# A change to a kernel

A Trainium2 kernel in raw Bass. Each change is traced through the code before it is run; then its result is given, and at the end why.

## The inputs

From the reference program:

~~~python
kernel_name = 'mk_seq_postln_d1_jaxref_r8_7ab0b0'
_drawn_inputs = setup_inputs
def setup_inputs(seed: int=0):
    np.random.seed(seed)
    _w = jnp.asarray
    def _L0_attn_setup():
        import jax, jax.numpy as jnp
        import numpy as np
        import math
        HIDDEN = 128
        HEADS = 16
        HEAD = HIDDEN // HEADS
        B, N = (2, 256)
        NEG_INF = -10000.0
        key = jax.random.key(seed)
        k1, k2, k3, k4, k5 = jax.random.split(key, 5)
        s = 1.0 / math.sqrt(HIDDEN)
        return {'encodings': jax.random.normal(k1, (B, N, HIDDEN), dtype=jnp.float32), 'attn_w': jax.random.uniform(k2, (3 * HIDDEN, HIDDEN), minval=-s, maxval=s, dtype=jnp.float32), 'attn_b': jax.random.uniform(k3, (3 * HIDDEN,), minval=-s, maxval=s, dtype=jnp.float32), 'out_w': jax.random.uniform(k4, (HIDDEN, HIDDEN), minval=-s, maxval=s, dtype=jnp.float32), 'out_b': jax.random.uniform(k5, (HIDDEN,), minval=-s, maxval=s, dtype=jnp.float32)}
    _L0_attn_in = _L0_attn_setup()
    def _L0_ffn_setup():
        import jax, jax.numpy as jnp
        import numpy as np
        INT8_MAX = 127.0
        def _absmax_scale(x, axes):
            amax = jnp.max(jnp.abs(x), axis=axes, keepdims=True)
            return jnp.maximum(amax, 1e-12) / INT8_MAX
        key = jax.random.key(seed)
        k1, k2 = jax.random.split(key)
        lhs = jax.random.normal(k1, (4, 1024, 128), dtype=jnp.float32)
        rhs = jax.random.normal(k2, (128, 128), dtype=jnp.float32)
        return {'lhs': lhs, 'rhs': rhs}
    _L0_ffn_in = _L0_ffn_setup()
    _d = {'L0_attn_encodings': _L0_attn_in['encodings'], 'L0_attn_attn_w': _L0_attn_in['attn_w'], 'L0_attn_attn_b': _L0_attn_in['attn_b'], 'L0_attn_out_w': _L0_attn_in['out_w'], 'L0_attn_out_b': _L0_attn_in['out_b'], 'L0_ffn_rhs': _L0_ffn_in['rhs']}
    _x0 = _d['L0_attn_encodings']
    _d['L0_attn_encodings'] = jax.random.normal(jax.random.fold_in(jax.random.key(seed), 1), (16, 256, 128), dtype=_x0.dtype)
    del _x0
    return _d
def setup_inputs(seed=0):
    import zlib
    import numpy as np
    out = dict(_drawn_inputs(seed))
    spreads = {}
    factors = {}
    for name, (base, spread) in spreads.items():
        noise = np.random.default_rng([zlib.crc32(name.encode()), seed]).standard_normal(out[name].shape)
        drawn = base * np.exp(spread * noise) if base else spread * noise
        out[name] = jnp.asarray(drawn.astype(out[name].dtype))
    for name, factor in factors.items():
        out[name] = (out[name] * factor).astype(out[name].dtype)
    return out
~~~

## The kernel

This version passes the check below. Parts that the changes do not touch are left out, as marked.

~~~python
import concourse.bass as bass
from concourse import mybir
from contextlib import ExitStack
F32 = mybir.dt.float32
BF16 = mybir.dt.bfloat16
ACT = mybir.ActivationFunctionType
ALU = mybir.AluOpType
AX = mybir.AxisListType
NBATCH, TOK, DIM = 16, 256, 128
HEADS, HD = 16, 8
PAIRS = HEADS // 2
TILES = TOK // 128
KB = 64
PARTS = 3
Q_PART = (1, 0, 0, 2, 1, 0)
K_PART = (0, 0, 1, 0, 1, 2)
PART_SLOTS = (2, 1, 0, 0, 0, 0, 1, 2)
RUNS = ((1, 0), (4, 5))
assert all(PART_SLOTS[RUNS[w][r // 3] + r % 3] == part[r] for w, part in enumerate((Q_PART, K_PART)) for r in range(6))
NPROD = len(Q_PART)
ROWS = HD * NPROD
SHIFT_ROW = 124
DEPTH = SHIFT_ROW + 4
WARM = 10
QK_RING, XT_RING, RING = 4, 4, 3
SCALE = float(HD) ** -0.5
MASKED = -1e30
MAGIC = 12582912.0
INT8_MAX = 127.0
EPS = 1e-5
UNITS = [(b * KB, 4 * g + o, n) for g in range(2)
         for b, n in ((0, 2), (1, 2), (2, 4), (3, 4)) for o in range(0, 4, n)]
NU = len(UNITS)
HALF = NU // 2
PV_GROUPS = [(0, 1), (2, 3), (4,), (5,), (6, 7), (8, 9), (10,), (11,)]
NPV = len(PV_GROUPS)
PV_OF_UNIT = {u: n for n, us in enumerate(PV_GROUPS) for u in us}
MAX_BANKS, EXP_BANKS = 2, 3
def real(b):
    return 0 <= b < NBATCH
def phases(phase, before={}):
    for b in range(-3, NBATCH + 3):
        if b in before:
            before[b]()
        phase(b)
def max_unit(b, u):
    return (b + 1, u + HALF) if u < HALF else (b + 2, u - HALF)
def build_program(nc, x, xt, wqkv_t, bqkv, wo_t, bo, rhs_t, out):
    ctx = ExitStack()
    with ctx:
        def sb(name, shape, dt=F32):
            return ctx.enter_context(nc.sbuf_tensor(name, shape, dt))
        def ps(name, shape, dt=F32):
            return ctx.enter_context(nc.psum_tensor(name, shape, dt))
        def sem(name):
            return ctx.enter_context(nc.semaphore(name))
# ... lines 57 to 73 left out
        minus_half = sb("minus_half", [128, TILES])
        warm = sb("warm", [128, 512], BF16)
        table_taken = sb("table_taken", [128, 1])
        ones_b = sb("ones_b", [2, TOK], BF16)
        x_in = [sb(f"x_in{i}", [128, TILES, DIM]) for i in range(RING)]
        xt_in = [sb(f"xt_in{i}", [128, TOK]) for i in range(XT_RING)]
        qk_f = sb("qk_f", [128, 2, TOK])
        qk_rest = sb("qk_rest", [128, 2, TOK])
        qk_parts = sb("qk_parts", [128, len(PART_SLOTS), TOK], BF16)
        part = [qk_parts[:, 2 - n:6 + n:3 + 2 * n, :] for n in range(PARTS)]
        first_again = qk_parts[:, 3:5, :]
        q_move = [sb(f"q_move{i}", [128, PAIRS, TOK], BF16) for i in range(QK_RING)]
        k_stat = [sb(f"k_stat{i}", [128, PAIRS, 2, TOK], BF16) for i in range(QK_RING)]
        v_stat = [sb(f"v_stat{i}", [128, 4, PAIRS, 32]) for i in range(RING)]
# ... lines 88 to 107 left out
        image = [[nc.dram_tensor(f"image{w}{i}", (128, NPROD, TOK), BF16, kind="Internal").ap()
# ... lines 109 to 118 left out
        pool_setup = sem("pool_setup")
        dve_setup = sem("dve_setup")
        pe_setup = sem("pe_setup")
        rows_set = sem("rows_set")
        warm_zeroed = sem("warm_zeroed")
        warmed = sem("warmed")
        ones_loaded = sem("ones_loaded")
        x_loaded = [sem(f"x_loaded{i}") for i in range(RING)]
        xt_loaded = [sem(f"xt_loaded{i}") for i in range(XT_RING)]
        image_written = [sem(f"image_written{i}") for i in range(QK_RING)]
# ... lines 129 to 143 left out
        shift_made = signal("shift_made", 3)
        qk_proj = signal("qk_proj")
        qk_out = signal("qk_out", 4)
        qk_split = signal("qk_split", 4)
# ... lines 148 to 151 left out
        normed = signal("normed", 2)
# ... lines 153 to 156 left out
        y_made = signal("y_made", 5)
        rstd_made = signal("rstd_made", 4)
# ... lines 159 to 169 left out
        def wait(eng, sig, b, n=None):
            if real(b):
                eng.wait_ge(sig[1], per[sig[0]] * b + (per[sig[0]] if n is None else n))
        def wait_ring(eng, sems, b, each, n=1):
            if real(b):
                eng.wait_ge(sems[b % len(sems)], 16 * (each * (b // len(sems)) + n))
        def tiles_of(bank, u):
            key, _, n = UNITS[u]
            e = TOK - key
            return bank[:, 0:n * e].rearrange("k (p q) -> k p q", q=e)
        POOL_FIRST = 8 + 2 + (QK_RING - 1) + (QK_RING - 2)
        POOL_SETUP = POOL_FIRST + 3 * RING
        DVE_SETUP = 10
        block = ctx.enter_context(nc.Block())
        @block.sync
        def _(sp):
            sp.dma_start(xt_in[0][:, :], xt[0]).then_inc(xt_loaded[0], 16)
            sp.dma_start(wqkv[:, :, :], wqkv_t).then_inc(w_in, 16)
            sp.dma_start(bias[:, :], bqkv).then_inc(bias_in, 16)
            sp.dma_start(wo[:, :], wo_t).then_inc(wo_in, 16)
            sp.dma_start(bo_all[:, :], bo.rearrange("(a n) -> a n", a=1).to_broadcast([128, DIM])).then_inc(wo_in, 16)
            sp.dma_start(rhst[:, :], rhs_t).then_inc(rhs_in, 16)
            sp.dma_start(xt_in[1][:, :], xt[1]).then_inc(xt_loaded[1], 16)
            def load_xt(b):
                if not real(b) or b < 2:
                    return
                wait(sp, v_proj, b - XT_RING)
                sp.dma_start(xt_in[b % XT_RING][:, :], xt[b]).then_inc(xt_loaded[b % XT_RING], 16)
            def load_x(b):
                if not real(b):
                    return
                wait(sp, xb_made, b - RING)
                sp.dma_start(x_in[b % RING][:, :, :],
                             x[b].rearrange("(t p) d -> p t d", p=128)).then_inc(x_loaded[b % RING], 16)
            def write_image(b, half):
                if not real(b):
                    return
                wait(sp, qk_split, b, 3 + half)
                if half == 0:
                    wait_ring(sp, qk_loaded, b - QK_RING, 4, 4)
                for w in range(2):
                    at = RUNS[w][half]
                    sp.dma_start(image[w][b % QK_RING][:, 3 * half:3 * half + 3, :],
                                 qk_parts[:, at:at + 3, :]).then_inc(image_written[b % QK_RING], 16)
            def read_image(b):
                if not real(b):
                    return
                wait_ring(sp, image_written, b, 4, 4)
                wait(sp, exp_scores, b - QK_RING)
                slot = b % QK_RING
                for s in range(2):
                    rows = slice(s * ROWS, (s + 1) * ROWS)
                    q = image[0][slot].rearrange("(p s i) r q -> s (i r) p q", s=2, i=HD)
                    k = image[1][slot].rearrange("(p s i) r q -> s (i r) p q", s=2, i=HD)
                    sp.dma_start(q_move[slot][rows, :, :], q[s]).then_inc(qk_loaded[slot], 16)
                    sp.dma_start(k_stat[slot][rows, :, s, :], k[s]).then_inc(qk_loaded[slot], 16)
            def load_shift(b):
                if not real(b):
                    return
                wait(sp, shift_made, b)
                wait(sp, exp_scores, b - QK_RING)
                for part in range(2):
                    row = SHIFT_ROW + 2 * part
                    sp.dma_start(q_move[b % QK_RING][row:row + 2, :, :].rearrange("s p (c q) -> s (p c) q", q=32),
                                 shift[:, part, :]).then_inc(shift_loaded, 16)
            def store(b):
                if not real(b):
                    return
                wait(sp, o_made, b)
                sp.dma_start(out[b].rearrange("(t p) d -> p t d", p=128), o[:, :, :]).then_inc(stored, 16)
            def rows_stand():
                sp.wait_ge(rows_set, 3)
                load_ones((0, 1))
                sp.wait_ge(pool_setup, 1)
            def last_rows_stand():
                sp.wait_ge(pool_setup, POOL_FIRST)
                load_ones(range(2, QK_RING))
            def load_ones(slots):
                for i in slots:
                    for s in range(2):
                        for row in (SHIFT_ROW + s, SHIFT_ROW + 2 + s):
                            sp.dma_start(k_stat[i][row:row + 1, :, s, :],
                                         ones_b[0:1, :].unsqueeze(1).to_broadcast([1, PAIRS, TOK])).then_inc(ones_loaded, 16)
            def phase(b):
                load_xt(b + 4)
                load_x(b)
                write_image(b + 3, 0)
                store(b - 3)
                write_image(b + 3, 1)
                load_shift(b + 1)
                read_image(b + 3)
            phases(phase, {-3: rows_stand, -2: last_rows_stand})
            sp.wait_ge(stored, 16 * NBATCH)
        @block.gpsimd
        def _(pool):
            done = [0]
            def step(ins):
                done[0] += 1
                ins.then_inc(pool_setup, 1)
                pool.wait_ge(pool_setup, done[0])
            step(pool.memset(q_move[0][:, :, :].bitcast(F32), 0.0))
            step(pool.memset(ident[:, :], 0.0))
# ... lines 272 to 279 left out
                m = causal[64 * half:64 * half + 64, :]
                step(pool.affine_select(out=m, in_=m, compare_op=ALU.is_gt, fill=0.0,
                                        base=0, pattern=[[-1, KB]], channel_multiplier=1))
            for i in range(1, QK_RING):
                step(pool.memset(q_move[i][:, :, :].bitcast(F32), 0.0))
            for i in range(2, QK_RING):
                step(pool.memset(k_stat[i][:, :, :, :].bitcast(F32), 0.0))
            assert done[0] == POOL_FIRST, done[0]
            def rest_of_setup():
                for i in range(RING):
                    step(pool.memset(v_stat[i][:, :, :, :], 0.0))
                for i in range(RING):
                    step(pool.memset(v_stat[i][0:64, :, :, HD:HD + 1], 1.0))
                    step(pool.memset(v_stat[i][64:128, :, :, 16 + HD:16 + HD + 1], 1.0))
                assert done[0] == POOL_SETUP, done[0]
            def split(b, last):
                if not real(b) or b == 0:
                    return
                if not last:
                    wait(pool, qk_out, b)
                    pool.tensor_tensor(qk_rest[:, :, :], qk_f[:, :, :], part[0],
                                       ALU.subtract).then_inc(qk_split[1], 1)
                else:
                    wait(pool, qk_split, b, 3)
                    pool.tensor_tensor(part[2], qk_rest[:, :, :], part[1],
                                       ALU.subtract).then_inc(qk_split[1], 1)
            def add_bias(b):
                if not real(b):
                    return
                wait_ring(pool, x_loaded, b, 1)
                wait(pool, y_made, b - 1, 1)
                pool.tensor_tensor(xb[:, :, :], x_in[b % RING][:, :, :],
                                   bo_sum[:, :].unsqueeze(1).to_broadcast([128, TILES, DIM]),
                                   ALU.add).then_inc(xb_made[1], 1)
            def norm_factors(b, n, have, made):
                if not real(b):
                    return
                t, m = rstd[n], moments[n]
                wait(pool, have, b)
                pool.tensor_scalar(t[:, 0, :], m[:, :, 1], EPS, 1.0, ALU.add, ALU.mult).then_inc(made[1], 1)
                wait(pool, made, b, 1)
                pool.tensor_tensor(t[:, 0, :], t[:, 0, :], minus_half[:, :], ALU.pow).then_inc(made[1], 1)
                wait(pool, made, b, 2)
                pool.tensor_tensor(t[:, 1, :], m[:, :, 0], t[:, 0, :], ALU.mult).then_inc(made[1], 1)
                wait(pool, made, b, 3)
                pool.tensor_scalar(t[:, 1, :], t[:, 1, :], -1.0, 0.0, ALU.mult, ALU.add).then_inc(made[1], 1)
            def add_residual(b):
                if not real(b):
                    return
                wait(pool, ffn_scaled, b)
                wait(pool, o_made, b - 1)
                pool.tensor_tensor(r[:, :, :], ffn[:, :, :], z[b % RING][:, :, :], ALU.add).then_inc(r_made[1], 1)
            def sum_stands():
                pool.wait_ge(dve_setup, DVE_SETUP)
            def phase(b):
                add_residual(b - 3)
                split(b + 3, False)
                norm_factors(b - 3, 1, r_stats, rstd2_made)
                split(b + 3, True)
                add_bias(b - 1)
                norm_factors(b - 1, 0, y_made, rstd_made)
            phases(phase, {-2: rest_of_setup, 1: sum_stands})
        @block.scalar
        def _(act):
            def exponentials(b, u):
                if not real(b):
                    return
                key, p0, n = UNITS[u]
                cols = n * (TOK - key)
                wait(act, pv_done, b - 1, PV_OF_UNIT[u] + 1)
                wait(act, exp_scores, b, u + 1)
                act.activation(probs[u][:, 0:cols], exp_bank[u % EXP_BANKS][:, 0:cols], ACT.Exp,
                               scale=SCALE).then_inc(exp_done[1], 1)
            def qk_from_psum(b, w):
                if not real(b):
                    return
                if w == 0:
                    wait(act, qk_proj, b)
                    wait(act, qk_split, b - 1)
                    wait_ring(act, image_written, b - 1, 4, 4)
                src = bank_b[:, w * TOK:(w + 1) * TOK]
                for dst in (part[0][:, w, :], qk_f[:, w, :]):
                    if w == 1:
                        src = bank_b[:, TOK:2 * TOK].rearrange("c (b k) -> c b k", b=4)
                        dst = dst.rearrange("c (k b) -> c b k", b=4)
                    act.activation(dst, src, ACT.Identity, bias=bias[:, w:w + 1]).then_inc(qk_out[1], 1)
            def v_from_psum(b):
                if not real(b):
                    return
                wait(act, v_proj, b)
                wait(act, pv_done, b - RING)
                for s in range(2):
                    half = slice(64 * s, 64 * s + 64)
                    src = bank_a[half, 0:TOK].rearrange("k (b p i) -> k b p i", b=4, i=HD)
                    act.activation(v_stat[b % RING][half, :, :, 16 * s:16 * s + HD], src, ACT.Copy).then_inc(v_out[1], 1)
            def pv_from_psum(b):
                if not real(b):
                    return
                wait(act, pv_done, b)
                wait(act, pv_turned, b - 1)
                act.activation(heads_t[:, :, :], pv_bank[:, :, :], ACT.Copy).then_inc(pv_out[1], 1)
# ... lines 381 to 386 left out
            def norm1(b):
                if not real(b):
                    return
                wait(act, rstd_made, b)
                for t in range(TILES):
                    act.activation(z[b % RING][:, t, :], y[:, t, :], ACT.Identity, bias=rstd[0][:, 1, t:t + 1],
                                   scale=rstd[0][:, 0, t:t + 1]).then_inc(z_made[1], 1)
            def round_z(b):
                if not real(b):
                    return
                wait(act, zscale_made, b)
                wait(act, zq_turned, b - 1)
                for t in range(TILES):
                    act.activation(zq[:, t, :], z[b % RING][:, t, :], ACT.Copy, bias=MAGIC,
                                   scale=zscale[:, 2, t:t + 1]).then_inc(zq_made[1], 1)
            def zq_from_psum(b):
                if not real(b):
                    return
                wait(act, zq_turned, b)
                wait(act, ffn_done, b - 1)
                act.activation(zq_t[:, :], bank_a[:, 0:TOK], ACT.Copy, bias=-MAGIC).then_inc(zq_out[1], 1)
            def norm2(b):
                if not real(b):
                    return
                wait(act, rstd2_made, b)
                if real(b - 1):
                    act.wait_ge(stored, 16 * b)
                for t in range(TILES):
                    act.activation(o[:, t, :], r[:, t, :], ACT.Identity, bias=rstd[1][:, 1, t:t + 1],
                                   scale=rstd[1][:, 0, t:t + 1]).then_inc(o_made[1], 1)
            act.wait_ge(warm_zeroed, 1)
            act.activation(table_taken[:, :], warm[:, 0:1], ACT.Exp).then_inc(warmed, 1)
            act.wait_ge(bias_in, 16)
            def v_columns_stand():
                act.wait_ge(pool_setup, POOL_SETUP)
            def phase(b):
                for u in range(NU):
                    exponentials(b, u)
                    if u == 1:
                        qk_from_psum(b + 3, 0)
                    if u == 2:
                        qk_from_psum(b + 3, 1)
                    if u == 3:
                        pv_from_psum(b - 1)
                    if u == 4:
                        norm1(b - 2)
                    if u == 5:
                        v_from_psum(b + 1)
                    if u == 6:
                        norm2(b - 3)
                    if u == 7:
                        heads_from_psum(b - 1)
                    if u == 9:
                        round_z(b - 2)
                    if u == 11:
                        zq_from_psum(b - 2)
            phases(phase, {-1: v_columns_stand})
        @block.vector
        def _(dve):
            def step(ins, n):
                ins.then_inc(dve_setup, 1)
                dve.wait_ge(dve_setup, n)
            dve.memset(warm[:, :].bitcast(F32), 0.0).then_inc(warm_zeroed, 1)
            dve.memset(ones_b[:, :], 1.0).then_inc(rows_set, 1)
            for i in range(2):
                dve.memset(k_stat[i][:, :, :, :].bitcast(F32), 0.0).then_inc(rows_set, 1)
            dve.memset(part_max[:, :, :], MASKED).then_inc(rows_set, 1)
            dve.wait_ge(rows_set, 4)
            def rhs_scales():
                dve.wait_ge(pool_setup, 10)
                dve.wait_ge(bias_in, 16)
                step(dve.tensor_scalar(bv_all[:, :], ones[:, :], bias[:, 2:3], None, ALU.mult), 1)
                dve.wait_ge(rhs_in, 16)
                step(dve.tensor_reduce(rcol[:, 0:1], rhst[:, :], op=ALU.max, axis=AX.X, apply_absolute_value=True), 2)
                step(dve.tensor_scalar(rcol[:, 1:2], rcol[:, 0:1], 1e-12, 1.0 / INT8_MAX, ALU.max, ALU.mult), 3)
                step(dve.reciprocal(rcol[:, 2:3], rcol[:, 1:2]), 4)
# ... lines 463 to 473 left out
            def maxima(b, u):
                if not real(b):
                    return
                key, p0, n = UNITS[u]
                blk = key // KB
                o32 = part_max[:, blk, :].rearrange("k (p c) -> k p c", c=8)[:, p0:p0 + n, 2 * blk:8]
                wait(dve, max_scores, b, u + 1)
                if u == 0:
                    wait(dve, max_joined, b - 1)
                dve.tensor_reduce(o32, max_bank[u % MAX_BANKS][:, 0:n * (TOK - key)].rearrange("k (c q) -> k c q", q=32),
                                  op=ALU.max, axis=AX.X, apply_transpose=True).then_inc(max_read[1], 1)
            def join_maxima(b):
                if not real(b):
# ... lines 487 to 490 left out
                                  op=ALU.max, axis=AX.X).then_inc(max_joined[1], 1)
            def second_part(b):
                if real(b):
                    wait(dve, qk_split, b, 1)
                    dve.tensor_copy(part[1], qk_rest[:, :, :]).then_inc(qk_split[1], 1)
                    dve.tensor_copy(first_again, part[0]).then_inc(qk_split[1], 1)
            def make_shift(b, step):
                if not real(b):
                    return
                if step == 0:
                    wait(dve, max_turned, b)
                    dve.tensor_reduce(bank_b[:, 64:96], bank_b[:, 0:64].rearrange("c (w q) -> c q w", w=2),
                                      op=ALU.max, axis=AX.X, negate=True).then_inc(shift_made[1], 1)
                elif step == 1:
                    wait(dve, shift_made, b, 1)
                    if b > 0:
                        dve.wait_ge(shift_loaded, 32 * b)
                    dve.tensor_copy(shift[:, 0, :], bank_b[:, 64:96]).then_inc(shift_made[1], 1)
                else:
                    wait(dve, shift_made, b, 2)
                    dve.tensor_tensor(shift[:, 1, :], bank_b[:, 64:96], shift[:, 0, :],
                                      ALU.subtract).then_inc(shift_made[1], 1)
            def normalise(b, step):
                if not real(b):
                    return
                cols = bank_b[:, :].rearrange("q (h c) -> q h c", c=16)
                if step == 0:
                    wait(dve, pv_turned, b)
                    dve.reciprocal(rden[:, :], cols[:, :, HD]).then_inc(normed[1], 1)
                else:
                    wait(dve, normed, b, 1)
                    wait(dve, heads_turned, b - 1)
                    dve.tensor_tensor(heads[:, :, :].rearrange("q t (h i) -> q (t h) i", i=HD), cols[:, :, 0:HD],
                                      rden[:, :].unsqueeze(2).to_broadcast([128, 32, HD]),
                                      ALU.mult).then_inc(normed[1], 1)
# ... lines 526 to 543 left out
            def scales(b, step):
                if not real(b):
                    return
                if step == 0:
                    wait(dve, z_made, b)
                    wait(dve, zq_made, b - 1)
                    wait(dve, ffn_scaled, b - 1)
                    dve.tensor_reduce(zscale[:, 0, :], z[b % RING][:, :, :], op=ALU.max, axis=AX.X,
                                      apply_absolute_value=True).then_inc(zscale_made[1], 1)
                elif step == 1:
                    wait(dve, zscale_made, b, 1)
                    dve.tensor_scalar(zscale[:, 1, :], zscale[:, 0, :], 1e-12, 1.0 / INT8_MAX, ALU.max,
                                      ALU.mult).then_inc(zscale_made[1], 1)
                else:
                    wait(dve, zscale_made, b, 2)
                    dve.reciprocal(zscale[:, 2, :], zscale[:, 1, :]).then_inc(zscale_made[1], 1)
# ... lines 560 to 568 left out
            def second_stats(b, step):
                if not real(b):
                    return
                if step == 0:
                    wait(dve, r_made, b)
                    for t in range(TILES):
                        dve.bn_stats(stats[1][:, t, :], r[:, t, :]).then_inc(r_stats[1], 1)
                else:
                    wait(dve, r_stats, b, 2)
                    wait(dve, rstd2_made, b - 1)
                    for t in range(TILES):
                        dve.bn_aggr(moments[1][:, t, :], stats[1][:, t, :]).then_inc(r_stats[1], 1)
            def phase(b):
                for u in range(NU):
                    if u == HALF:
                        join_maxima(b + 1)
                    maxima(*max_unit(b, u))
                    if u == 0 and b == -2:
                        second_part(b + 3)
                    if u == 1:
                        scale_ffn(b - 3)
                    if u == 3:
                        second_stats(b - 3, 0)
                    if u == 4:
                        second_stats(b - 3, 1)
                    if u == 5:
                        normalise(b - 1, 0)
                        scales(b - 2, 0)
                        normalise(b - 1, 1)
                    if u == 6:
                        scales(b - 2, 1)
                        if b >= -1:
                            second_part(b + 3)
                    if u == 7:
                        make_shift(b + 1, 0)
                        scales(b - 2, 2)
                        make_shift(b + 1, 1)
                    if u == 8:
                        make_shift(b + 1, 2)
                    if u == 9:
                        first_sum(b - 1, 0)
                    if u == 10:
                        first_sum(b - 1, 1)
                    if u == 11:
                        first_sum(b - 1, 2)
            first = 0
            rhs_scales()
            wait(dve, qk_out, first)
            dve.tensor_tensor(qk_rest[:, :, :], qk_f[:, :, :], part[0],
                              ALU.subtract).then_inc(qk_split[1], 1)
            second_part(first)
            wait(dve, qk_split, first, 3)
            dve.tensor_tensor(part[2], qk_rest[:, :, :], part[1],
                              ALU.subtract).then_inc(qk_split[1], 1)
            set_up()
            phases(phase)
        @block.tensor
        def _(pe):
# ... lines 627 to 636 left out
            def scores_for_max(b, u):
# ... lines 638 to 643 left out
                before = u - MAX_BANKS
                wait(pe, max_read, b if before >= 0 else b - 1, before % NU + 1)
                scores(b, u, bank, SHIFT_ROW).then_inc(max_scores[1], 1)
            def scores_for_exp(b, u):
                if not real(b):
                    return
                if u == 0:
                    if b == 0:
                        pe.wait_ge(ones_loaded, 16 * 4 * QK_RING)
                    pe.wait_ge(shift_loaded, 32 * (b + 1))
                before = u - EXP_BANKS
                wait(pe, exp_done, b if before >= 0 else b - 1, before % NU + 1)
                scores(b, u, exp_bank[u % EXP_BANKS], DEPTH).then_inc(exp_scores[1], 1)
            def pv(b, n):
                if not real(b):
# ... lines 659 to 673 left out
            def turn_maxima(b):
                if not real(b):
                    return
                wait(pe, max_joined, b)
                if real(b - 2):
                    wait(pe, normed, b - 2)
                else:
                    wait(pe, qk_out, b + 2)
                for s in range(2):
                    last = pe.matmul(bank_b[64 * s:64 * s + 64, 0:64], key_max[:, :], ident[:, 64 * s:64 * s + 64],
                                     start=True, stop=True)
                last.then_inc(max_turned[1], 1)
            def project_qk(b):
                if not real(b):
                    return
                wait_ring(pe, xt_loaded, b, 1)
                if real(b - 3):
                    wait(pe, shift_made, b - 3)
                else:
                    wait(pe, qk_out, b - 1)
                for w in range(2):
                    last = pe.matmul(bank_b[:, w * TOK:(w + 1) * TOK], wqkv[:, w, :], xt_in[b % XT_RING][:, :],
                                     start=(w == 0), stop=True, skip_group_check=True)
                last.then_inc(qk_proj[1], 1)
            def project_v(b):
# ... lines 699 to 703 left out
                elif real(b - 3):
                    wait(pe, y_made, b - 3, 1)
                else:
                    wait(pe, v_out, b - 1)
# ... lines 708 to 714 left out
            def turn_pv(b):
                if not real(b):
                    return
                wait(pe, pv_out, b)
                if real(b + 4):
                    wait(pe, qk_out, b + 4)
                elif real(b + 1):
                    wait(pe, shift_made, b + 1)
                else:
                    wait(pe, normed, b - 1)
                for t in range(TILES):
                    for g in range(2):
# ... lines 727 to 729 left out
            def turn_heads(b):
                if not real(b):
                    return
                wait(pe, normed, b)
                if real(b + 2):
                    wait(pe, v_out, b + 2)
# ... lines 736 to 759 left out
            def feed_forward(b):
                if not real(b):
                    return
                wait(pe, zq_out, b)
                for t in range(TILES):
                    last = pe.matmul(bank_a[:, t * DIM:(t + 1) * DIM], zq_t[:, t * 128:(t + 1) * 128], rhs_q[:, :],
                                     start=(t == 0), stop=True, skip_group_check=True)
                last.then_inc(ffn_done[1], 1)
            def setup():
                pe.wait_ge(wo_in, 32)
                pe.wait_ge(dve_setup, 7)
                pe.matmul(bank_a[:, 0:DIM], bv_all[:, :], wo[:, :], start=True, stop=True).then_inc(pe_setup, 1)
                pe.matmul(max_bank[0][:, 0:DIM], ones[:, :], rhs_diag[:, :], start=True, stop=True).then_inc(pe_setup, 1)
                pe.wait_ge(dve_setup, 9)
                pe.transpose(bank_a[:, 256:320].bitcast(BF16), rhs_tq[:, :], identb[:, :]).then_inc(pe_setup, 1)
                pe.wait_ge(dve_setup, 10)
            def warm_up(n):
                pe.wait_ge(warm_zeroed, 1)
                for _ in range(n):
                    last = pe.matmul(exp_bank[0][:, :], warm[:, 0:128], warm[:, :], start=True, stop=True)
                last.then_inc(warmed, 1)
            def phase(b):
                for u in range(NU):
                    if b == -2 and u == HALF:
                        setup()
                        warm_up(WARM)
                    scores_for_max(*max_unit(b, u))
                    scores_for_exp(b, u)
                    if b == -1 or (b == -2 and u >= HALF):
                        warm_up(1)
                    if u == 0:
                        pv(b - 1, 5)
                        feed_forward(b - 3)
                        project_qk(b + 3)
                    if u == 1:
                        pv(b - 1, 6)
                    if u == 2:
                        pv(b - 1, 7)
                    if u == 3:
                        project_v(b + 1)
                    if u == 4:
                        turn_pv(b - 1)
                    if u == 5:
                        pv(b, 0)
                    if u == 6:
                        pv(b, 1)
                        turn_heads(b - 1)
                    if u == 7:
                        turn_maxima(b + 1)
                        pv(b, 2)
                    if u == 8:
                        project_out(b - 1)
                    if u == 9:
                        pv(b, 3)
                    if u == 10:
                        pv(b, 4)
                    if u == 11:
                        turn_zq(b - 2)
            pe.wait_ge(w_in, 16)
            phases(phase)
def kernel(L0_attn_encodings, L0_attn_attn_w, L0_attn_attn_b, L0_attn_out_w, L0_attn_out_b, L0_ffn_rhs):
    import numpy as np
    import concourse.bacc as bacc
# ... lines 823 to 836 left out
    args = [nc.dram_tensor(n, a.shape, mybir.dt.from_np(a.dtype), kind="ExternalInput").ap() for n, a in arrays.items()]
    out = nc.dram_tensor("out_dram", (NBATCH, TOK, DIM), F32, kind="ExternalOutput").ap()
# ... lines 839 to 842 left out
~~~

## The check

Each version is built for the chip and then run in the instruction-level simulator with its race detector on. The run must end, and the outputs must be finite and agree with the reference within bounds. A version can fail by a data race, a semaphore race, a deadlock, NaN or inf, wrong values, a read of memory that it has not written, or a refusal by the build. The simulator fills memory that was never written with NaN and refuses most reads of bytes that still belong to an earlier tile.

## Change 1, to the kernel above

~~~diff
--- before.py
+++ after.py
@@ -31,7 +31,7 @@
 UNITS = [(b * KB, 4 * g + o, n) for g in range(2)
          for b, n in ((0, 2), (1, 2), (2, 4), (3, 4)) for o in range(0, 4, n)]
 NU = len(UNITS)
-HALF = NU // 2
+LEAD = 10
 PV_GROUPS = [(0, 1), (2, 3), (4,), (5,), (6, 7), (8, 9), (10,), (11,)]
 NPV = len(PV_GROUPS)
 PV_OF_UNIT = {u: n for n, us in enumerate(PV_GROUPS) for u in us}
@@ -39,12 +39,13 @@
 def real(b):
     return 0 <= b < NBATCH
 def phases(phase, before={}):
-    for b in range(-3, NBATCH + 3):
+    for b in range(-4, NBATCH + 3):
         if b in before:
             before[b]()
         phase(b)
 def max_unit(b, u):
-    return (b + 1, u + HALF) if u < HALF else (b + 2, u - HALF)
+    ahead, unit = divmod(u + LEAD, NU)
+    return b + 1 + ahead, unit
 def build_program(nc, x, xt, wqkv_t, bqkv, wo_t, bo, rhs_t, out):
     ctx = ExitStack()
     with ctx:
@@ -74,14 +75,14 @@
         minus_half = sb("minus_half", [128, TILES])
         warm = sb("warm", [128, 512], BF16)
         table_taken = sb("table_taken", [128, 1])
-        ones_b = sb("ones_b", [2, TOK], BF16)
+        shift_on = sb("shift_on", [128, 2, TOK], BF16)
         x_in = [sb(f"x_in{i}", [128, TILES, DIM]) for i in range(RING)]
         xt_in = [sb(f"xt_in{i}", [128, TOK]) for i in range(XT_RING)]
         qk_f = sb("qk_f", [128, 2, TOK])
         qk_rest = sb("qk_rest", [128, 2, TOK])
-        qk_parts = sb("qk_parts", [128, len(PART_SLOTS), TOK], BF16)
-        part = [qk_parts[:, 2 - n:6 + n:3 + 2 * n, :] for n in range(PARTS)]
-        first_again = qk_parts[:, 3:5, :]
+        qk_parts = [sb(f"qk_parts{i}", [128, len(PART_SLOTS), TOK], BF16) for i in range(2)]
+        part = [[qk_parts[i][:, 2 - n:6 + n:3 + 2 * n, :] for n in range(PARTS)] for i in range(2)]
+        first_again = [qk_parts[i][:, 3:5, :] for i in range(2)]
         q_move = [sb(f"q_move{i}", [128, PAIRS, TOK], BF16) for i in range(QK_RING)]
         k_stat = [sb(f"k_stat{i}", [128, PAIRS, 2, TOK], BF16) for i in range(QK_RING)]
         v_stat = [sb(f"v_stat{i}", [128, 4, PAIRS, 32]) for i in range(RING)]
@@ -177,8 +178,9 @@
             key, _, n = UNITS[u]
             e = TOK - key
             return bank[:, 0:n * e].rearrange("k (p q) -> k p q", q=e)
-        POOL_FIRST = 8 + 2 + (QK_RING - 1) + (QK_RING - 2)
-        POOL_SETUP = POOL_FIRST + 3 * RING
+        POOL_FIRST = 14
+        POOL_ROWS = POOL_FIRST + 2 * (QK_RING - 2)
+        POOL_SETUP = POOL_ROWS + 3 * RING
         DVE_SETUP = 10
         block = ctx.enter_context(nc.Block())
         @block.sync
@@ -210,7 +212,7 @@
                 for w in range(2):
                     at = RUNS[w][half]
                     sp.dma_start(image[w][b % QK_RING][:, 3 * half:3 * half + 3, :],
-                                 qk_parts[:, at:at + 3, :]).then_inc(image_written[b % QK_RING], 16)
+                                 qk_parts[b % 2][:, at:at + 3, :]).then_inc(image_written[b % QK_RING], 16)
             def read_image(b):
                 if not real(b):
                     return
@@ -237,28 +239,26 @@
                     return
                 wait(sp, o_made, b)
                 sp.dma_start(out[b].rearrange("(t p) d -> p t d", p=128), o[:, :, :]).then_inc(stored, 16)
+            def set_shift_rows(slots):
+                for i in slots:
+                    sp.dma_start(k_stat[i][SHIFT_ROW:DEPTH, :, :, :],
+                                 shift_on[SHIFT_ROW:DEPTH, :, :].unsqueeze(1).to_broadcast([4, PAIRS, 2, TOK])).then_inc(ones_loaded, 16)
             def rows_stand():
-                sp.wait_ge(rows_set, 3)
-                load_ones((0, 1))
-                sp.wait_ge(pool_setup, 1)
+                sp.wait_ge(rows_set, 2)
+                sp.wait_ge(pool_setup, POOL_FIRST)
+                set_shift_rows((0, 1))
             def last_rows_stand():
-                sp.wait_ge(pool_setup, POOL_FIRST)
-                load_ones(range(2, QK_RING))
-            def load_ones(slots):
-                for i in slots:
-                    for s in range(2):
-                        for row in (SHIFT_ROW + s, SHIFT_ROW + 2 + s):
-                            sp.dma_start(k_stat[i][row:row + 1, :, s, :],
-                                         ones_b[0:1, :].unsqueeze(1).to_broadcast([1, PAIRS, TOK])).then_inc(ones_loaded, 16)
+                sp.wait_ge(pool_setup, POOL_ROWS)
+                set_shift_rows(range(2, QK_RING))
             def phase(b):
-                load_xt(b + 4)
                 load_x(b)
                 write_image(b + 3, 0)
-                store(b - 3)
                 write_image(b + 3, 1)
                 load_shift(b + 1)
+                load_xt(b + 5)
                 read_image(b + 3)
-            phases(phase, {-3: rows_stand, -2: last_rows_stand})
+                store(b - 3)
+            phases(phase, {-3: rows_stand, -1: last_rows_stand})
             sp.wait_ge(stored, 16 * NBATCH)
         @block.gpsimd
         def _(pool):
@@ -280,11 +280,17 @@
                 m = causal[64 * half:64 * half + 64, :]
                 step(pool.affine_select(out=m, in_=m, compare_op=ALU.is_gt, fill=0.0,
                                         base=0, pattern=[[-1, KB]], channel_multiplier=1))
-            for i in range(1, QK_RING):
-                step(pool.memset(q_move[i][:, :, :].bitcast(F32), 0.0))
-            for i in range(2, QK_RING):
-                step(pool.memset(k_stat[i][:, :, :, :].bitcast(F32), 0.0))
+            step(pool.memset(shift_on[:, :, :], 0.0))
+            for row in (SHIFT_ROW, SHIFT_ROW + 2):
+                step(pool.affine_select(out=shift_on[:, :, :], in_=shift_on[:, :, :], compare_op=ALU.not_equal, fill=1.0,
+                                        base=-row, pattern=[[-1, 2], [0, TOK]], channel_multiplier=1))
+            step(pool.memset(q_move[1][:, :, :].bitcast(F32), 0.0))
             assert done[0] == POOL_FIRST, done[0]
+            def last_rows():
+                for i in range(2, QK_RING):
+                    step(pool.memset(q_move[i][:, :, :].bitcast(F32), 0.0))
+                    step(pool.memset(k_stat[i][:, :, :, :].bitcast(F32), 0.0))
+                assert done[0] == POOL_ROWS, done[0]
             def rest_of_setup():
                 for i in range(RING):
                     step(pool.memset(v_stat[i][:, :, :, :], 0.0))
@@ -295,13 +301,16 @@
             def split(b, last):
                 if not real(b) or b == 0:
                     return
+                first, second, third = part[b % 2]
                 if not last:
                     wait(pool, qk_out, b)
-                    pool.tensor_tensor(qk_rest[:, :, :], qk_f[:, :, :], part[0],
+                    wait(pool, qk_split, b - 1)
+                    pool.tensor_tensor(qk_rest[:, :, :], qk_f[:, :, :], first,
                                        ALU.subtract).then_inc(qk_split[1], 1)
+                    pool.tensor_copy(first_again[b % 2], first).then_inc(qk_split[1], 1)
                 else:
                     wait(pool, qk_split, b, 3)
-                    pool.tensor_tensor(part[2], qk_rest[:, :, :], part[1],
+                    pool.tensor_tensor(third, qk_rest[:, :, :], second,
                                        ALU.subtract).then_inc(qk_split[1], 1)
             def add_bias(b):
                 if not real(b):
@@ -332,13 +341,13 @@
             def sum_stands():
                 pool.wait_ge(dve_setup, DVE_SETUP)
             def phase(b):
+                norm_factors(b - 2, 0, y_made, rstd_made)
+                split(b + 3, True)
                 add_residual(b - 3)
-                split(b + 3, False)
+                add_bias(b - 1)
                 norm_factors(b - 3, 1, r_stats, rstd2_made)
-                split(b + 3, True)
-                add_bias(b - 1)
-                norm_factors(b - 1, 0, y_made, rstd_made)
-            phases(phase, {-2: rest_of_setup, 1: sum_stands})
+                split(b + 4, False)
+            phases(phase, {-3: last_rows, -1: rest_of_setup, 1: sum_stands})
         @block.scalar
         def _(act):
             def exponentials(b, u):
@@ -355,10 +364,10 @@
                     return
                 if w == 0:
                     wait(act, qk_proj, b)
-                    wait(act, qk_split, b - 1)
-                    wait_ring(act, image_written, b - 1, 4, 4)
+                    wait(act, qk_split, b - 1, 1)
+                    wait_ring(act, image_written, b - 2, 4, 4)
                 src = bank_b[:, w * TOK:(w + 1) * TOK]
-                for dst in (part[0][:, w, :], qk_f[:, w, :]):
+                for dst in (part[b % 2][0][:, w, :], qk_f[:, w, :]):
                     if w == 1:
                         src = bank_b[:, TOK:2 * TOK].rearrange("c (b k) -> c b k", b=4)
                         dst = dst.rearrange("c (k b) -> c b k", b=4)
@@ -366,6 +375,8 @@
             def v_from_psum(b):
                 if not real(b):
                     return
+                if b == 0:
+                    act.wait_ge(pool_setup, POOL_SETUP)
                 wait(act, v_proj, b)
                 wait(act, pv_done, b - RING)
                 for s in range(2):
@@ -417,41 +428,38 @@
             act.wait_ge(warm_zeroed, 1)
             act.activation(table_taken[:, :], warm[:, 0:1], ACT.Exp).then_inc(warmed, 1)
             act.wait_ge(bias_in, 16)
-            def v_columns_stand():
-                act.wait_ge(pool_setup, POOL_SETUP)
             def phase(b):
                 for u in range(NU):
                     exponentials(b, u)
-                    if u == 1:
-                        qk_from_psum(b + 3, 0)
+                    if u == 0:
+                        zq_from_psum(b - 3)
                     if u == 2:
-                        qk_from_psum(b + 3, 1)
+                        norm1(b - 2)
                     if u == 3:
                         pv_from_psum(b - 1)
                     if u == 4:
-                        norm1(b - 2)
-                    if u == 5:
                         v_from_psum(b + 1)
-                    if u == 6:
-                        norm2(b - 3)
                     if u == 7:
+                        round_z(b - 2)
+                    if u == 8:
                         heads_from_psum(b - 1)
                     if u == 9:
-                        round_z(b - 2)
+                        norm2(b - 3)
+                    if u == 10:
+                        qk_from_psum(b + 4, 0)
                     if u == 11:
-                        zq_from_psum(b - 2)
-            phases(phase, {-1: v_columns_stand})
+                        qk_from_psum(b + 4, 1)
+            phases(phase)
         @block.vector
         def _(dve):
             def step(ins, n):
                 ins.then_inc(dve_setup, 1)
                 dve.wait_ge(dve_setup, n)
             dve.memset(warm[:, :].bitcast(F32), 0.0).then_inc(warm_zeroed, 1)
-            dve.memset(ones_b[:, :], 1.0).then_inc(rows_set, 1)
             for i in range(2):
                 dve.memset(k_stat[i][:, :, :, :].bitcast(F32), 0.0).then_inc(rows_set, 1)
             dve.memset(part_max[:, :, :], MASKED).then_inc(rows_set, 1)
-            dve.wait_ge(rows_set, 4)
+            dve.wait_ge(rows_set, 3)
             def rhs_scales():
                 dve.wait_ge(pool_setup, 10)
                 dve.wait_ge(bias_in, 16)
@@ -491,9 +499,8 @@
                                   op=ALU.max, axis=AX.X).then_inc(max_joined[1], 1)
             def second_part(b):
                 if real(b):
-                    wait(dve, qk_split, b, 1)
-                    dve.tensor_copy(part[1], qk_rest[:, :, :]).then_inc(qk_split[1], 1)
-                    dve.tensor_copy(first_again, part[0]).then_inc(qk_split[1], 1)
+                    wait(dve, qk_split, b, 2)
+                    dve.tensor_copy(part[b % 2][1], qk_rest[:, :, :]).then_inc(qk_split[1], 1)
             def make_shift(b, step):
                 if not real(b):
                     return
@@ -580,45 +587,41 @@
                         dve.bn_aggr(moments[1][:, t, :], stats[1][:, t, :]).then_inc(r_stats[1], 1)
             def phase(b):
                 for u in range(NU):
-                    if u == HALF:
+                    maxima(*max_unit(b, u))
+                    if u == 0:
+                        first_sum(b - 2, 2)
+                        if b > -3:
+                            second_part(b + 3)
+                    if u == 1:
                         join_maxima(b + 1)
-                    maxima(*max_unit(b, u))
-                    if u == 0 and b == -2:
-                        second_part(b + 3)
-                    if u == 1:
+                    if u == 2:
                         scale_ffn(b - 3)
                     if u == 3:
+                        make_shift(b + 1, 0)
+                        make_shift(b + 1, 1)
+                    if u == 4:
+                        make_shift(b + 1, 2)
+                        scales(b - 2, 0)
+                    if u == 5:
                         second_stats(b - 3, 0)
-                    if u == 4:
+                        scales(b - 2, 1)
+                    if u == 6:
+                        normalise(b - 1, 0)
                         second_stats(b - 3, 1)
-                    if u == 5:
-                        normalise(b - 1, 0)
-                        scales(b - 2, 0)
+                        scales(b - 2, 2)
                         normalise(b - 1, 1)
-                    if u == 6:
-                        scales(b - 2, 1)
-                        if b >= -1:
-                            second_part(b + 3)
-                    if u == 7:
-                        make_shift(b + 1, 0)
-                        scales(b - 2, 2)
-                        make_shift(b + 1, 1)
-                    if u == 8:
-                        make_shift(b + 1, 2)
-                    if u == 9:
+                    if u == 10:
                         first_sum(b - 1, 0)
-                    if u == 10:
+                    if u == 11:
                         first_sum(b - 1, 1)
-                    if u == 11:
-                        first_sum(b - 1, 2)
-            first = 0
             rhs_scales()
-            wait(dve, qk_out, first)
-            dve.tensor_tensor(qk_rest[:, :, :], qk_f[:, :, :], part[0],
+            wait(dve, qk_out, 0)
+            dve.tensor_tensor(qk_rest[:, :, :], qk_f[:, :, :], part[0][0],
                               ALU.subtract).then_inc(qk_split[1], 1)
-            second_part(first)
-            wait(dve, qk_split, first, 3)
-            dve.tensor_tensor(part[2], qk_rest[:, :, :], part[1],
+            dve.tensor_copy(first_again[0], part[0][0]).then_inc(qk_split[1], 1)
+            second_part(0)
+            wait(dve, qk_split, 0, 3)
+            dve.tensor_tensor(part[0][2], qk_rest[:, :, :], part[0][1],
                               ALU.subtract).then_inc(qk_split[1], 1)
             set_up()
             phases(phase)
@@ -649,7 +652,7 @@
                     return
                 if u == 0:
                     if b == 0:
-                        pe.wait_ge(ones_loaded, 16 * 4 * QK_RING)
+                        pe.wait_ge(ones_loaded, 16 * QK_RING)
                     pe.wait_ge(shift_loaded, 32 * (b + 1))
                 before = u - EXP_BANKS
                 wait(pe, exp_done, b if before >= 0 else b - 1, before % NU + 1)
@@ -675,10 +678,10 @@
                 if not real(b):
                     return
                 wait(pe, max_joined, b)
-                if real(b - 2):
-                    wait(pe, normed, b - 2)
-                else:
+                if real(b + 2):
                     wait(pe, qk_out, b + 2)
+                else:
+                    wait(pe, normed, b - 3)
                 for s in range(2):
                     last = pe.matmul(bank_b[64 * s:64 * s + 64, 0:64], key_max[:, :], ident[:, 64 * s:64 * s + 64],
                                      start=True, stop=True)
@@ -687,7 +690,9 @@
                 if not real(b):
                     return
                 wait_ring(pe, xt_loaded, b, 1)
-                if real(b - 3):
+                if real(b - 5):
+                    wait(pe, normed, b - 5)
+                elif real(b - 3):
                     wait(pe, shift_made, b - 3)
                 else:
                     wait(pe, qk_out, b - 1)
@@ -716,10 +721,8 @@
                 if not real(b):
                     return
                 wait(pe, pv_out, b)
-                if real(b + 4):
-                    wait(pe, qk_out, b + 4)
-                elif real(b + 1):
-                    wait(pe, shift_made, b + 1)
+                if real(b + 2):
+                    wait(pe, shift_made, b + 2)
                 else:
                     wait(pe, normed, b - 1)
                 for t in range(TILES):
@@ -780,43 +783,41 @@
                 last.then_inc(warmed, 1)
             def phase(b):
                 for u in range(NU):
-                    if b == -2 and u == HALF:
-                        setup()
-                        warm_up(WARM)
                     scores_for_max(*max_unit(b, u))
                     scores_for_exp(b, u)
-                    if b == -1 or (b == -2 and u >= HALF):
+                    if b == -1 or (b == -2 and u >= NU - LEAD):
                         warm_up(1)
                     if u == 0:
                         pv(b - 1, 5)
-                        feed_forward(b - 3)
-                        project_qk(b + 3)
                     if u == 1:
                         pv(b - 1, 6)
+                        feed_forward(b - 3)
                     if u == 2:
+                        turn_maxima(b + 1)
                         pv(b - 1, 7)
                     if u == 3:
                         project_v(b + 1)
-                    if u == 4:
+                    if u == 5:
                         turn_pv(b - 1)
-                    if u == 5:
                         pv(b, 0)
                     if u == 6:
                         pv(b, 1)
+                    if u == 7:
                         turn_heads(b - 1)
-                    if u == 7:
-                        turn_maxima(b + 1)
                         pv(b, 2)
-                    if u == 8:
+                    if u == 9:
                         project_out(b - 1)
-                    if u == 9:
+                        project_qk(b + 4)
                         pv(b, 3)
                     if u == 10:
                         pv(b, 4)
                     if u == 11:
                         turn_zq(b - 2)
+            def setup_and_warm_up():
+                setup()
+                warm_up(WARM)
             pe.wait_ge(w_in, 16)
-            phases(phase)
+            phases(phase, {-2: setup_and_warm_up})
 def kernel(L0_attn_encodings, L0_attn_attn_w, L0_attn_attn_b, L0_attn_out_w, L0_attn_out_b, L0_ffn_rhs):
     import numpy as np
     import concourse.bacc as bacc
~~~

### Trace

1. Hunks in order.
- `HALF` becomes `LEAD = 10`; `phases` starts at -4; `max_unit` uses divmod.
- `ones_b` goes, `shift_on [128,2,TOK]` comes; `qk_parts`, `part`, `first_again` become pairs.
- `POOL_FIRST = 14`, `POOL_ROWS`, `POOL_SETUP` change.
- SP: image source by parity, `set_shift_rows`, `load_xt(b + 5)`, `store` last.
- Pool: `shift_on` built, `last_rows`, `first_again` copied here, phase reordered, `split(b + 4, False)`.
- ACT: `qk_split` wait of 1, `image_written` of b-2, `v_from_psum` takes the setup wait, phase reordered.
- DVE: `rows_set` 3, `second_part` shorter, phase reordered.
- PE: `ones_loaded` 64, bank_b waits in `turn_maxima`, `project_qk` and `turn_pv`, phase reordered, setup before phase -2.

2. Setup counts. Pool had 8+2 steps before its loops. Now come one memset, two `affine_select` and `q_move[1]`: 14. `last_rows` adds 4: 18 = 14+2*2. `rest_of_setup` adds 3+6: 27 = 18+9. All asserts hold. `rows_set`: two `k_stat` memsets make 2, `part_max` makes 3; SP waits 2 and DVE 3. `ones_loaded`: four DMAs give 64 = 16*4.

3. Does `shift_on` hold the right rows? The expression is p - row - s, with fill 1 where it is zero. Row 124 gives (124, s=0) and (125, s=1); row 126 gives (126, 0) and (127, 1). The removed code set `SHIFT_ROW + s` and `SHIFT_ROW + 2 + s`, the same set. The other half of each row gets 0 from the memset. The source broadcast [4,8,2,256] matches the destination shape. DMA rows 124..127 do not meet `read_image` rows 0..95. Slots 0, 1 are zeroed by DVE before `rows_set` 2; slots 2, 3 by step 18, before `last_rows_stand`. `read_image(2)` runs in SP phase -1, after that wait. Values and order agree.

4. Can `qk_split` be met by the wrong increment? Per batch: Pool 1 (rest), Pool 2 (first again), DVE 3, Pool 4. DVE waits 2 before 3, Pool waits 3 before 4, and the next batch's first waits for all of b-1. Batch 0 does all four on DVE with the same values, and `split` skips it. The order is one chain.

5. Buffers of the split. ACT for batch b overwrites `qk_f` after `qk_split` 4(b-1)+1, when the subtract has read it; the later copy reads only `part[(b-1)%2]`. `part[b%2][0]` was last read for b-2 by the image DMAs, closed by `wait_ring(act, image_written, b - 2, 4, 4)`; those DMAs follow the b-2 copy and split. `qk_rest` is overwritten only after `wait(pool, qk_split, b - 1)`. Half 0 of the image takes slots 1..3 and 4..6, ready at 3; half 1 takes 0..2 and 5..7, ready at 4. Pool's write of slots 0 and 7 misses half 0.

6. Maxima: u=0,1 give units 10, 11 of b+1; u=2..11 give 0..9 of b+2. `join_maxima(b + 1)` at u=1 follows unit 11, and `maxima(b+2,0)` comes after it. PE `turn_maxima(b+1)` at u=2 waits `max_joined`; its preceding `scores_for_max(b+2,0)` needs from DVE only reads already issued there. Phase -2, u=2 is the first real unit, after setup has released `max_bank[0]` through `dve_setup` 9.

7. bank_b, the riskiest. Order in phase b: `turn_maxima(b+1)`, shift, `turn_pv(b-1)`, normalise, `project_qk(b+4)`, ACT out.
- `turn_maxima(b')` waits `qk_out(b'+2)`: the last projection. For b'=14, 15 no projection precedes, and `normed(b'-3)` is 11, 12, exactly the last `turn_pv`.
- `turn_pv(b')` waits `shift_made(b'+2)`; for 14 and 15 it waits `normed(b'-1)`, the last user.
- `project_qk`: batches 1 and 2 wait `qk_out(b-1)`; 3 and 4 wait `shift_made(0)`, `(1)`, with no real `turn_pv` between; 5 waits `normed(0)`, in phase 1.
Every handover is closed.

8. bank_a: feed_forward u1, project_v u3, turn_heads u7, project_out u9, turn_zq u11. The cyclic order is the former one, so the printed `y_made(b-3,1)` and `v_out(b+2)` waits still name the preceding user. The bodies and some waits of these are left out.

9. Start-up cycle? PE phase -4 projects batch 0 with `xt_in[0]`; ACT phase -4 empties it; DVE's prelude splits it. ACT phase -3 needs `qk_split` 1, done. SP phase -3 writes and reads image 0, and loads xt 2. PE setup at -2 needs `dve_setup`; DVE reaches `set_up` without phase work. Pool phase -3 ends with `split(1, False)`, DVE phase -2 does `second_part(1)`, Pool phase -2 finishes it. ACT phase -2 for batch 2 needs image 0 only. ACT phase -1 waits 27, which Pool reaches before its phase -1, needing only `qk_out(2)`. No cycle.

10. Steady cycle? SP phase b: image b+3 needs DVE u0 and Pool's early split; `load_xt(b+5)` needs `v_proj(b+1)` at PE u3; `read_image(b+3)` needs exp of b-1, and is wanted at PE phase b+1 u2. `store(b-3)` needs ACT u9, and norm2 needs store of b-4 from the earlier SP phase. Pool: `y_made(b-2)` DVE u0, qk u0, ffn u2, r_stats u6, `qk_out(b+4)` ACT u11. DVE u4 waits z from ACT u2, fed by Pool's first item. DVE u6 waits `turn_pv` at PE u5. PE u9 waits `normed` and ACT u8. All point backwards.

11. Other reused buffers. `xt_in`: slot (b+5)%4 is freed by `v_proj(b+1)`; the projection of b+1 is earlier on PE. z ring: norm1(b-2) follows `rstd_made(b-2)`, and Pool issued `add_residual(b-5)` two phases before, its result awaited through `r_stats`. `y` and `rstd[0]`: DVE waits `z_made(b-2)` at u4 before `first_sum(b-1,0)` at u10. `rstd[1]`: `add_residual` waits `o_made(b-1)` first. zscale: `scale_ffn(b-3)` u2 precedes scales u4, with `ffn_scaled` waited. `v_stat`: ACT waits 27 before the first write; PE gets the ones through ACT.

12. Tail: phase 18 gives zq_from_psum(15), feed_forward(15), norm2(15) and store(15). Each chain ends. Growth is about 4.5 KiB per partition, with the printed rings far below the limit. Pool touches no PSUM in the new copy. A left-out line using `HALF` or an old `rows_set` count cannot be judged.

13. No fault follows from the printed lines. The riskiest new access is `project_qk(b+4)` over bank_b after the pv transpose, closed by `wait(pe, normed, b - 5)`. The forecast is a pass.

Verdict before the run: it passes the check (chance of passing: 82 in 100).

### Result

The version passed the check. It also gave the right result on a Trainium2 chip.

## Why change 1 passed

A near version failed with a data race:

~~~text
RaceCondition: Single-core race (core 0)
WRITE(qk_rest) without proper synchronization with prior op READ(qk_rest) which is DVE instruction #12, but this WRITE is only synchronized with DVE instructions through #9.
Prior Instruction I-1983 : DVE TensorTensor wait:S[qk_split]>=3 out=[dt.bfloat16@qk_parts0_set:[[2048, 128], [1792, 2], [1, 256]]] in=[dt.float32@qk_rest_set:[[512, 128], [1, 512]], dt.bfloat16@qk_parts0_set+256:[[2048, 128], [1280, 2], [1, 256]]] op=AluOpType.subtract  update:S[qk_split]++1
[cut]
~~~

From that version to this one:

~~~diff
--- before.py
+++ after.py
@@ -305,4 +305,5 @@
                 if not last:
                     wait(pool, qk_out, b)
+                    wait(pool, qk_split, b - 1)
                     pool.tensor_tensor(qk_rest[:, :, :], qk_f[:, :, :], first,
                                        ALU.subtract).then_inc(qk_split[1], 1)
~~~

The easiest place to break is the single `qk_rest`. `qk_parts` is doubled, and `split(b + 4, False)` now ends Pool's phase.

ACT may fill batch b once `wait(act, qk_split, b - 1, 1)` passes. So, by that wait alone, `qk_out` for b proves only that the previous batch's first subtract has finished with `qk_f`. The wait says nothing about the last subtract, which may still read `qk_rest`.

The added `wait(pool, qk_split, b - 1)` asks for all four increments of the previous batch before Pool overwrites `qk_rest`.

The near version lacks only that line. Its message names the prior read: a DVE subtract that waits `qk_split` for 3 and writes `qk_parts0`, which is batch 0's third part. The unordered write is not named; it is likely Pool's first subtract of batch 1. In the printed code, with waits not counted, DVE #9 matches batch 0's first subtract and #12 its last, which fits the weaker ACT wait.

The old kernel had ACT wait for the whole of `qk_split` of b-1, which ordered the Pool write through `qk_out`.

The deciding rule comes from the message and the code: a compute write needs a wait or an explicit drain that covers the last reader. The Trainium skill's overview agrees that engines run in parallel and order only through semaphores.

The trace in hindsight. The forecast was right. Step 5 decided it: it quotes `wait(pool, qk_split, b - 1)` as the guard of `qk_rest`, and the near version's race confirms that guard. Step 13 ranks bank_b as riskiest instead, though step 7 closes bank_b with correct batch numbers.

Two phrases in step 9 are false. "ACT phase -2 for batch 2 needs image 0 only": it also needs `qk_proj` and `qk_split` at 5, from `wait(act, qk_split, b - 1, 1)`. "needing only `qk_out(2)`": Pool's `split(2, False)` also waits `qk_split` at 8. Neither creates a cycle.

Steps 6, 8, 10 and 11 rest partly on left-out lines. The pass settles their doubts about start-up and bank_a order for the checker; the chip run gave the right result.

To carry over. When a producer's wait is relaxed to an earlier count so that it can run ahead into doubled buffers, check each scratch buffer left single: if its last reader comes after that count, its next writer needs a wait or an explicit drain that covers that reader, because the producer's relaxed wait no longer implies it.
